# A change to a kernel

A Trainium2 kernel in raw Bass. Each change is traced through the code before it is run; then its result is given, and at the end why.

## The kernel

This version passes the check below. Parts that the changes do not touch are left out, as marked.

~~~python
from contextlib import ExitStack
import itertools
import math
import numpy as np
import concourse.bass as bass
from concourse import mybir
F32 = mybir.dt.float32
BF16 = mybir.dt.bfloat16
I32 = mybir.dt.int32
I16 = mybir.dt.int16
ALU = mybir.AluOpType
ACT = mybir.ActivationFunctionType
# ... lines 13 to 16 left out
SLOTS = 4
# ... lines 18 to 33 left out
def padded_edges(edges):
    return -(-edges // (SLOTS * HALF)) * SLOTS * HALF
# ... lines 36 to 46 left out
class Half:
    def __init__(self, rel, count, counter=None):
        self.rel, self.count, self.counter = rel, count, counter or Counter()
        self.slot, self.pair_slot, self.parity = rel % SLOTS, rel // 2 % 2, rel % 2
# ... lines 51 to 54 left out
    def number(self, scale=1, plus=0):
        return self.counter.value(SLOTS * scale, self.rel * scale + plus)
    def upto(self, back=0):
        return self.counter.value(SLOTS, self.rel + 1 - back)
    def pair_upto(self, back=0):
        return self.counter.value(SLOTS // 2, self.rel // 2 + 1 - back)
    def pair(self):
        return self.counter.value(SLOTS // 2, self.rel // 2)
    def uses(self, scale, back=0):
        return self.counter.value(scale, (self.rel // SLOTS + 1 - back) * scale)
# ... lines 65 to 67 left out
def all_halves(iterations, step, behind):
    count = iterations * SLOTS
    for n in range(count + behind):
        step(Half(n, count))
def for_halves(eng, iterations, step, behind, alone=()):
    count = iterations * SLOTS
    written = sorted(set(range(min(2, iterations))) | set(alone))
    for n, here in enumerate(written):
        for i in range(here * SLOTS, (here + 1) * SLOTS):
            step(Half(i, count))
        end = (written + [iterations])[n + 1]
        if end > here + 1:
            with eng.Fori(here + 1, end) as it:
                counter = Counter(eng, it, here + 1)
                for s in range(SLOTS):
# ... lines 83 to 86 left out
    def __init__(self, rel, tiles, rows, counter=None):
        self.rel, self.tiles, self.rows, self.counter = rel, tiles, rows, counter or Counter()
# ... lines 89 to 121 left out
class Rows:
    def __init__(self, layer, engine, chunk, start, apart, rows, halves):
        self.layer, self.engine, self.chunk = layer, engine, chunk
        self.start, self.apart, self.rows = start, apart, rows
        self.first = start + apart + 2
        self.count = (halves - 2 - self.first) // apart + 1
# ... lines 128 to 131 left out
    def iterations(self):
        return [(self.first + k * self.apart) // SLOTS for k in range(self.count)]
# ... lines 134 to 141 left out
def complete_after(edges, nodes, halves):
    whole = nodes // (UNIT_TILES * P)
    ends = [edges / HALF * math.sqrt((u + 1) * UNIT_TILES * P / nodes) for u in range(whole)]
    return [min(2 * math.ceil((e + 1.5) / 2), halves) for e in ends] + [halves]
def build(nc, x, src, dst, edge_attr, edge_weight, W_lin, Wf1, bf1, Wf2, bf2, Wm1, bm1, Wm2, bm2,
# ... lines 147 to 149 left out
    iterations = edges // (SLOTS * HALF)
    halves = iterations * SLOTS
    chunks = halves * HALF_CHUNKS
    pairs = halves // 2
# ... lines 154 to 157 left out
    complete = complete_after(edges, nodes, halves)
    early = [u for u in units if complete[u.rel] < halves]
# ... lines 160 to 165 left out
    row_halves = [Rows(0, "sp", 3, 16, 22, 12, halves),
                  Rows(0, "act", 2, 16, 32, 8, halves),
                  Rows(1, "sp", 3, 16, 18, 15, halves),
                  Rows(1, "act", 2, 16, 20, 13, halves)]
# ... lines 170 to 178 left out
    near_dram = nc.dram_tensor("near_lengths", (halves, HALF), F32).ap()
# ... lines 180 to 185 left out
    ident = sb("ident", [P, P])
# ... lines 187 to 215 left out
    bases = sb("bases", [1, halves], I32)
# ... lines 217 to 223 left out
    sent = sb("sent", [P, SLOTS, HALF_CHUNKS, P])
# ... lines 225 to 254 left out
    bank = [ctx.enter_context(nc.psum_tensor(f"bank{i}", [P, HALF], F32)) for i in range(8)]
    quads = [b[:, :].rearrange("p (j c) -> p j c", j=4) for b in bank]
    filtA = [bank[i] for i in (0, 1, 6, 7)]
    filtB = quads[2:4]
    filt1 = [quads[i] for i in (1, 2, 3, 6)]
# ... lines 260 to 299 left out
    def edge_sems(layer):
        by_dma = {"r_in": sems(f"L{layer}_r_in", 2), "landed": sems(f"L{layer}_landed", SLOTS)}
        own = (("squared", "basis", "capped", "exped", "logged", "soft"),
               ("act1", "filt2", "act2", "dots", "scaled", "dot", "ways"))[layer]
        return by_dma | {k: sem(f"L{layer}_{k}") for k in
                         ("filt1", "filt", "msg", "window", "added") + own}
# ... lines 306 to 313 left out
    def output_bank(u):
        return quads[0 if u is units[-1] else 7]
# ... lines 316 to 350 left out
    def _(pool):
        g = nc.gpsimd
        g.memset(ident[:], 0.0).then_inc(s_pool, 1)
        pool.wait_ge(s_pool, 1)
        g.affine_select(out=ident[:], in_=ident[:], compare_op=ALU.not_equal, fill=1.0, base=0,
# ... lines 356 to 393 left out
        def gather(sm, table, layer):
            for n in range(halves):
                if n >= SLOTS:
                    pool.wait_ge(sm["msg"], n - SLOTS + 1)
                for j in range(HALF_CHUNKS):
# ... lines 399 to 403 left out
                    pool.indirect_dma_start(sent[:, n % SLOTS, j, :], None, table,
                                            bass.IndirectOffsetOnAxis(pick, 0))\
                        .then_inc(sm["landed"][n % SLOTS], 16)
# ... lines 407 to 412 left out
    def _(sp):
# ... lines 414 to 463 left out
        def load_basis(h):
# ... lines 465 to 467 left out
            wait(sp, L0["filt1"], read)
# ... lines 469 to 499 left out
        for u in units:
# ... lines 501 to 507 left out
            if u.rel == len(units) - 3:
                sp.wait_ge(s_const, 8)
                sp.wait_ge(d_near, 16)
                load_basis(Half(0, halves))
        all_halves(iterations, move_basis, 2)
        def load_embedding(h):
# ... lines 514 to 516 left out
            wait(sp, L1["filt1"], h.pair_upto(2))
# ... lines 518 to 530 left out
        for n in range(SLOTS):
            load_embedding(Half(n, halves))
        store_units(units, s_rows, v_dram, table_rows, s_table)
        for n in range(SLOTS, halves):
            load_embedding(Half(n, halves))
# ... lines 536 to 540 left out
    def _(act):
# ... lines 542 to 552 left out
        def copy_product(sm, u):
# ... lines 554 to 556 left out
            a.activation(rows_out[slot][0:u.rows, 0:u.tiles, :],
                         quads[2 + u.slot][0:u.rows, 0:u.tiles, :], ACT.Copy)\
# ... lines 559 to 609 left out
        def place_rows(layer, sm, n):
            for r in rows_of_layer(layer):
# ... lines 612 to 615 left out
                wait(act, sm["msg"], n - SLOTS + 1)
                a.activation(sent[:, n % SLOTS, r.chunk, :], by_rows[r.engine][:, k % 2, :],
# ... lines 618 to 671 left out
        def layer1(h):
            place_rows(1, L1, h.rel - 2)
            if h.parity == 0 and h.real():
                g = h.pair_slot
                wait(act, L1["filt1"], h.pair_upto())
# ... lines 677 to 683 left out
                    wait(act, L1["filt"], b.upto(3))
                    a.activation(h2[:, g, :], bank[0][:], ACT.Silu, bias=b1_c)\
                        .then_inc(L1["act2"], 1)
            u = early_at(h.rel - 8)
            if u is not None:
                wait(act, dense1["moments"], u.upto())
                a.preload_act_table_set("natural_log_exp_and_others")
                root(dense1, u)
                a.preload_act_table_set("silu_and_others")
            own_rows(1, h, v_dram)
        all_halves(iterations, layer1, 1)
        a.preload_act_table_set("natural_log_exp_and_others")
        for u in late:
            root(dense1, u)
        all_roots(dense1_any)
    @block.tensor
    def _(pe):
        t_ = nc.tensor
        pe.wait_ge(s_ident, 1)
        pe.wait_ge(d_wlin, 16)
        t_.transpose(bank[6][:, 0:P], W_lin_sb[:], ident[:]).then_inc(s_wT, 1)
        turns = [0]
        def turn_rows(rows):
            if turns[0] >= 2:
                pe.wait_ge(s_turned, turns[0] - 1)
            for j, r in enumerate(rows):
                last = t_.transpose(quads[6 + turns[0] % 2][:, j, 0:pairs], r,
                                    ident[0:pairs, 0:pairs])
            last.then_inc(s_turn, 1)
            turns[0] += 1
        def turn_all(tile_rows):
            for j in range(0, pair_chunks, 4):
                turn_rows([tile_rows[:, (j + i) * P:(j + i + 1) * P] for i in range(4)])
        pe.wait_ge(s_wTc, 1)
        def turn_unit(sm, u):
            pe.wait_ge(d_x[u.rel // 2], 16 * min(2, len(units) - u.rel // 2 * 2))
            wait(pe, sm["copied"], u.upto(2))
            for t in range(u.tiles):
                last = t_.transpose(bank[u.slot][:, t * P:t * P + u.rows], row_tile(u, t),
                                    ident[0:u.rows, 0:u.rows])
            last.then_inc(sm["turned"], 1)
        def product_unit(sm, u, weight):
            wait(pe, sm["copied"], u.upto())
            wait(pe, sm["ready"], u.upto(2))
            for t in range(u.tiles):
                last = t_.matmul(quads[2 + u.slot][0:u.rows, t, :],
                                 unit_T[:, u.slot, t * P:t * P + u.rows], weight[:],
                                 start=True, stop=True)
            last.then_inc(sm["product"], 1)
        for u in units:
            turn_unit(table0, u)
            if u.rel >= 1:
                product_unit(table0, units[u.rel - 1], W_linT)
            if u.rel == 6:
                pe.wait_ge(s_dve, 1)
                turn_all(src_f)
        product_unit(table0, units[-1], W_linT)
        pe.wait_ge(s_dve, 3)
        turn_all(rel2)
        pe.wait_ge(s_fits, 1)
        pe.wait_ge(s_const, 1)
        pe.wait_ge(s_turned, 4)
        t_.matmul(bank[6][0:1, 0:1], fits_row[:], ones[0:pairs, :], start=True, stop=True)\
            .then_inc(s_flag, 1)
        def turn_ways(part):
            c, first = part // 2, part % 2 * 4
            if part == 0:
                pe.wait_ge(d_rows[3], 16)
            wait(pe, s_ways_copied, part)
            for j in range(first, first + 4):
                last = t_.transpose(quads[3][:, j - first, 0:pairs],
                                    attr[:, j * P * 3 + c:((j + 1) * P - 1) * 3 + c + 1:3],
                                    ident[0:pairs, 0:pairs])
            last.then_inc(s_ways_turned, 1)
        def bias_onto(out_bank, n_tiles, rows, which, start, stop):
            return t_.matmul(out_bank[0:rows, 0:n_tiles, :], ones_bf[0:3, 0:rows],
                             bias3[0:3, which:which + 1, :].broadcast_to([3, n_tiles, P]),
                             start=start, stop=stop, skip_group_check=True)
        def products(out_bank, n_tiles, rows, lhs, weight, start, stop):
            for j in range(n_tiles):
# ... lines 764 to 769 stand in the diff
            b = h.before(2)
            wait(pe, sm["added"], b.upto())
            ps = winps[p][:, :].rearrange("p (k n) -> p k n", n=WINDOW)
            for k in range(outputs):
                for j in range(HALF_CHUNKS):
                    last = t_.matmul(ps[:, k, :], msg[:, p, j, k * P:(k + 1) * P],
                                     onehot[:, p, j, :], start=(j == 0),
                                     stop=(j == HALF_CHUNKS - 1))
            last.then_inc(sm["window"], 1)
        def every_window(sm, ev, h, outputs):
            p = h.parity
            first = h.number(all_windows // 2)
            with pe.Fori(1, all_windows // 2 + 1) as i:
                use = pe.snap(i + first)
                wait(pe, sm["msg"], h.upto())
                for q in range(2):
                    ps = winps[q][:, :].rearrange("p (k n) -> p k n", n=WINDOW)
                    pe.wait_ge(ev["onehot"][q], use)
                    pe.wait_ge(ev["added"][q], use)
                    for k in range(outputs):
                        for j in range(HALF_CHUNKS):
                            last = t_.matmul(ps[:, k, :], msg[:, p, j, k * P:(k + 1) * P],
                                             onehot[:, q, j, :], start=(j == 0),
                                             stop=(j == HALF_CHUNKS - 1))
                    last.then_inc(ev["window"][q], 1)
        def after(h, k):
            return Half(h.rel + k, h.count, h.counter)
        def hidden0(h):
            o = after(h, 1)
            wait(pe, L0["basis"], h.pair_upto())
            b = o.before(SLOTS)
            wait(pe, L0["soft"], b.upto())
            for part in range(2):
                cs = slice(part * HALF // 2, (part + 1) * HALF // 2)
                for q in (h, o):
                    rows = slice(q.parity * SPREAD, q.parity * SPREAD + RADIAL)
                    last = t_.matmul(filtA[q.slot][:, cs], Wf1_sb[rows, :],
                                     basis[rows, q.pair_slot, cs], start=True, stop=True,
                                     skip_group_check=True)
                    if part == 1:
                        last.then_inc(L0["filt1"], 1)
        def filter0(h):
            p = h.parity
            b = h.before(1)
            wait(pe, L0["msg"], b.upto())
            wait(pe, L0["soft"], h.upto())
            products(filtB[0], HALF_CHUNKS, P, lambda j: hid[:, p, j * P:(j + 1) * P],
                     Wf2_sb[:], True, False)
            bias_onto(filtB[0], HALF_CHUNKS, P, 0, False, True).then_inc(L0["filt"], 1)
        def hidden1(h):
            g = h.pair_slot
            wait(pe, L1["r_in"][g], h.uses(16))
            b = h.before(2)
            wait(pe, L1["act2"], b.pair_upto())
            t_.matmul(bank[0][:, :], w0_sb[:], emb_in[:, g, :], start=True, stop=True)\
                .then_inc(L1["filt1"], 1)
        def second1(h):
            g = h.pair_slot
            wait(pe, L1["act1"], h.pair_upto())
            t_.matmul(bank[0][:, :], w1_sb[:], h1[:, g, :], start=True, stop=True)\
                .then_inc(L1["filt2"], 1)
        def filter1(h):
            o = after(h, 1)
            g = h.pair_slot
            b = o.before(SLOTS)
            wait(pe, L1["msg"], b.upto())
            wait(pe, L1["act2"], h.pair_upto())
            for j in range(HALF_CHUNKS):
                for q in (h, o):
                    rows = slice(q.parity * HIDDEN, (q.parity + 1) * HIDDEN)
                    t_.matmul(filt1[q.slot][:, j, :], h2[rows, g, j * P:(j + 1) * P],
                              w2_sb[rows, :], start=(j == 0), stop=False, skip_group_check=True)
            for q in (h, o):
                three = slice(q.parity * HIDDEN, q.parity * HIDDEN + 3)
                t_.matmul(filt1[q.slot], ones_bf[three, :],
                          bias3[three, 2:3, :].broadcast_to([3, HALF_CHUNKS, P]),
                          start=False, stop=True, skip_group_check=True).then_inc(L1["filt"], 1)
        def first_unit(sm, u, out_bank):
            wait(pe, L0["added"], complete[u.rel] if sm is dense0 else halves)
            t_.matmul(out_bank[:, 0:u.cols], Wm1_sb[:], sums[:, 0, unit_cols(u)],
                      start=True, stop=True).then_inc(sm["first"], 1)
        def features(out_quads, u):
            t_.matmul(out_quads[0:u.rows, 0:u.tiles, :], ident[0:u.rows, 0:u.rows],
                      x_sb[0:u.rows, u.rel * UNIT_TILES:u.rel * UNIT_TILES + u.tiles, :],
                      start=True, stop=False, skip_group_check=True)
        def ahead_of_second(u, out_quads):
            features(out_quads, u)
            bias_onto(out_quads, u.tiles, u.rows, 1, False, False)
        def second_unit(sm, u, out_quads):
            wait(pe, sm["hidden"], u.upto())
            products(out_quads, u.tiles, u.rows,
                     lambda t: unit_hid[u.slot][:, t * P:t * P + u.rows], Wm2_sb[:], False, True)\
                .then_inc(sm["second"], 1)
        def turn_new(sm, u, out_bank):
            wait(pe, sm["normed"], u.upto())
            for t in range(u.tiles):
                last = t_.transpose(out_bank[:, t * P:t * P + u.rows], row_tile(u, t),
                                    ident[0:u.rows, 0:u.rows])
            last.then_inc(sm["turned"], 1)
        def turn_tiles(u, out_bank):
            for t in range(u.tiles):
                pe.wait_ge(s_tiles, t + 1)
                last = t_.transpose(out_bank[:, t * P:t * P + u.rows], row_tile(u, t),
                                    ident[0:u.rows, 0:u.rows])
            last.then_inc(dense0["turned"], 1)
        def up_unit(sm, u, out_quads):
            wait(pe, sm["copied"], u.upto())
            pe.wait_ge(d_up, 16 * 21)
            for t in range(u.tiles):
                last = t_.matmul(out_quads[0:u.rows, t, :],
                                 unit_T[:, u.slot, t * P:t * P + u.rows], W_up_sb[:],
                                 start=True, stop=True)
            last.then_inc(sm["product"], 1)
        def layer0(h):
            if ways_at(h) is not None and ways_at(h) < 6:
                turn_ways(ways_at(h))
            if h.parity == 0 and h.real():
# ... lines 887 to 892 stand in the diff
                filter0(b)
            u = early_at(h.rel - 7)
            if u is not None:
                wait(pe, s_rows, u.upto(1))
                first_unit(dense0, u, bank[3])
            u = early_at(h.rel - 9)
            if u is not None:
                wait(pe, dense0["hidden"], u.upto())
                ahead_of_second(u, quads[3])
                second_unit(dense0, u, quads[3])
            u = early_at(h.rel - 11)
            if u is not None and u is not early[-1]:
                turn_new(dense0, u, bank[3])
            u = early_at(h.rel - 12)
            if u is not None and u is not early[-1]:
                up_unit(dense0, u, quads[3])
        def finish0():
            a, b, c = early[-1], late[0], late[1]
            turn_new(dense0, a, bank[3])
            first_unit(dense0, b, bank[0])
            first_unit(dense0, c, bank[1])
            up_unit(dense0, a, quads[3])
            ahead_of_second(b, quads[6])
# ... lines 916 to 923 stand in the diff
            for u in units:
                first_unit(dense0_any, u, bank[0])
                ahead_of_second(u, quads[6])
                second_unit(dense0_any, u, quads[6])
                wait(pe, dense0_any["saved"], u.upto())
            for u in units:
                turn_new(dense0_any, u, bank[0])
                up_unit(dense0_any, u, quads[6])
                wait(pe, s_rows, u.upto())
        def output_unit(sm, u, out_quads):
            if sm is dense1_any:
                pe.wait_ge(L1["added"], halves)
            if sm is dense1_any or u not in late:
                features(out_quads, u)
            wait(pe, L1["added"], complete[u.rel] if sm is dense1 else halves)
            pe.wait_ge(s_weights, 2)
            for t in range(u.tiles):
                first = (u.rel * UNIT_TILES + t) * P
                for k, w in enumerate((W_outA, W_outB)):
                    last = t_.matmul(out_quads[0:u.rows, t, :], sums[:, k, first:first + u.rows],
                                     w[:], start=False, stop=t == u.tiles - 1 and k == 1,
                                     skip_group_check=True)
            last.then_inc(sm["second"], 1)
        def outputs_any():
            for u in units:
                output_unit(dense1_any, u, quads[6])
                wait(pe, dense1_any["saved"], u.upto())
        def layer1(h):
            if h.parity == 0 and h.real():
                hidden1(h)
            b = h.before(1)
            if h.parity == 1 and b.real():
                second1(b)
            b = h.before(3)
            if b.parity == 0 and b.real():
                filter1(b)
            b = h.before(5)
            if b.real():
                if b.rel == halves - 1:
# ... lines 963 to 968 stand in the diff
                wait(pe, s_done, u.upto(1))
                output_unit(dense1, u, output_bank(u))
        def layer0_any(h):
            if ways_at(h) == 0:
                for part in range(6):
                    turn_ways(part)
            if h.parity == 0:
                hidden0(h)
            filter0(h)
            every_window(L0, every[0], h, 1)
        def layer1_any(h):
            if h.parity == 0:
                hidden1(h)
                second1(h)
                filter1(h)
            every_window(L1, every[1], h, 2)
        def tables_read(sm):
            pe.wait_ge(sm["ready"], last_unit + 1)
        tables_read(table0)
        pe.wait_ge(d_weights, 16 * 5)
        pe.wait_ge(d_bparts, 48)
        pe.wait_ge(s_flag, 2)
        flag = pe.value_load(sorted_flag[0:1, 0:1], min_val=0, max_val=1)
        with pe.If(flag):
            all_halves(iterations, layer0, 6)
            finish0()
        with pe.Else():
            pe.wait_ge(s_dve, 2)
            turn_all(dst_f[:, :])
            for_halves(pe, iterations, layer0_any, 0, range(2, 6))
            units_any()
        flag = pe.value_load(sorted_flag[0:1, 0:1], min_val=0, max_val=1)
        with pe.If(flag):
            all_halves(iterations, layer1, 5)
            for u in late:
                output_unit(dense1, u, output_bank(u))
        with pe.Else():
            for_halves(pe, iterations, layer1_any, 0)
            outputs_any()
    @block.vector
    def _(dve):
        v = nc.vector
        steps = [0]
        def then(ins):
            steps[0] += 1
            ins.then_inc(s_own, 1)
            dve.wait_ge(s_own, steps[0])
        turned = [0]
        def copy_turn(tile_T):
            for j in (0, 4):
                turned[0] += 1
                dve.wait_ge(s_turn, turned[0])
                v.tensor_copy(tile_T[:, :, j:j + 4].rearrange("p g j -> p j g"),
                              quads[6 + (turned[0] - 1) % 2][:, :, 0:pairs]).then_inc(s_turned, 1)
        for w_sb in (w0_sb, w1_sb, W_up_sb, W_outA, W_outB):
            last = v.memset(w_sb[:], 0.0)
        last.then_inc(s_blocks, 1)
        dve.wait_ge(d_rows[0], 16)
        v.tensor_copy(src_f, src_i[:]).then_inc(s_dve, 1)
        dve.wait_ge(d_rows[1], 16)
        v.tensor_copy(dst_f[:], dst_i[:]).then_inc(s_dve, 1)
        dve.wait_ge(s_dve, 2)
        d3 = dst_f[:, :].rearrange("g (a b) -> g a b", b=HALF)
        v.tensor_tensor(rel_f, d3, d3[:, :, 0:1].broadcast_to([pairs, 2, HALF]),
                        ALU.subtract).then_inc(s_dve, 1)
        dve.wait_ge(d_rows[2], 16)
        then(v.tensor_scalar(beyond, wt_rows, 1.0, FAR, ALU.is_gt, ALU.mult))
        v.scalar_tensor_tensor(out=wt_rows, in0=wt_rows, scalar=0.0, in1=beyond, op0=ALU.max,
                               op1=ALU.add).then_inc(s_near, 1)
        dve.wait_ge(s_const, 8)
        delta = np.float32(CUTOFF) / np.float32(RADIAL - 1)
        number = neg_centers
        then(v.tensor_scalar(pair_no[:], number[:], 0.0, None, ALU.add))
        then(v.tensor_scalar(pair_no[SPREAD:P, :], number[SPREAD:P, :], float(SPREAD), None,
                             ALU.add))
        then(v.tensor_scalar(is_radial[:], number[:], float(RADIAL), None, ALU.is_lt))
        then(v.tensor_scalar(is_bessel[:], number[:], float(RADIAL), None, ALU.is_ge))
        then(v.tensor_scalar(exp_bias[:], number[:], -float(RADIAL), -1.0 / (BESSEL - 1), ALU.add,
                             ALU.mult))
        then(v.tensor_tensor(exp_bias[:], exp_bias[:], is_bessel[:], ALU.mult))
# ... lines 1049 to 1103 left out
        def cap0(h):
# ... lines 1105 to 1107 left out
            wait(dve, L0["filt1"], h.upto())
# ... lines 1109 to 1118 left out
        def rows_there(layer, sm, h):
            last = h.counter.start * SLOTS + h.rel
            fewer = sum(len(chunks_by_rows(layer, n)) for n in range(h.slot, last + 1, SLOTS))
            wait(dve, sm["landed"][h.slot],
                 h.counter.value(64, (h.rel // SLOTS + 1) * 64 - 16 * fewer))
# ... lines 1124 to 1126 left out
        def msg0(h):
# ... lines 1128 to 1132 left out
            v.tensor_tensor(msg[:, p, :, 0:P], filtB[0], sent[:, h.slot], ALU.mult)\
                .then_inc(L0["msg"], 1)
        def msg1(h):
            p = h.parity
            filt = filt1[h.slot].rearrange("p j (i m) -> p j i m", m=MUL)
# ... lines 1138 to 1167 left out
        def loop_layer(step, lag):
# ... lines 1169 to 1175 left out
            count = iterations * SLOTS
            for first in range(-lag, count, SLOTS):
                values = load_bases(max(first, 0), min(first + SLOTS, count) - max(first, 0))
                for i in range(first, min(first + SLOTS, count)):
                    step(Half(i + lag, count), values[i - max(first, 0)] if i >= 0 else None)
        def copy_way(part):
            c, first = part // 2, part % 2 * 4
            dve.wait_ge(s_ways_turned, part + 1)
            v.tensor_copy(dirT[:, :, first:first + 4, c].rearrange("p g j -> p j g"),
                          quads[3][:, :, 0:pairs]).then_inc(s_ways_copied, 1)
# ... lines 1186 to 1256 left out
        def finish0():
# ... lines 1258 to 1262 left out
            copy_rows(dense0, a, quads[3])
# ... lines 1264 to 1268 left out
            statistics(dense0, b, quads[6])
            statistics(dense0, c, quads[7])
            dve.wait_ge(dense0["inverse"], b.rel + 1)
            for t in range(b.tiles):
                v.tensor_scalar(row_tile(b, t), quads[6][0:b.rows, t, :],
# ... lines 1274 to 1276 left out
            normed_unit(c, quads[7])
            copy_turned(dense0, b, bank[0])
            copy_turned(dense0, c, bank[1])
            copy_rows(dense0, b, quads[6])
            copy_rows(dense0, c, quads[7])
# ... lines 1282 to 1285 left out
        def units_any():
# ... lines 1287 to 1289 left out
            for u in units:
# ... lines 1291 to 1301 left out
                statistics(dense0_any, u, quads[6])
                save_unit(dense0_any, u, quads[6])
            dve.wait_ge(dense0_any["inverse"], 1)
            for u in units:
# ... lines 1306 to 1308 left out
                copy_rows(dense0_any, u, quads[6])
# ... lines 1310 to 1313 left out
        def outputs_any():
            dve.wait_ge(dense1["inverse"], len(units))
            for u in units:
                statistics(dense1_any, u, quads[6])
                save_unit(dense1_any, u, quads[6])
# ... lines 1319 to 1322 left out
        def layer0(h, base):
# ... lines 1324 to 1334 left out
            if b4.real():
                one_hots(b4, L0)
                if h.rel == halves + 3:
# ... lines 1338 to 1349 left out
            if u is not None:
                assert h.rel < halves + 3
# ... lines 1352 to 1354 left out
            if u is not None:
                statistics(dense0, u, quads[3])
            u = early_at(h.rel - 11)
            if u is not None:
                normed_unit(u, quads[3])
# ... lines 1360 to 1363 left out
            if u is not None and u is not early[-1]:
                copy_rows(dense0, u, quads[3])
# ... lines 1366 to 1495 left out
~~~

## The check

Each version is built for the chip and then run in the instruction-level simulator with its race detector on. The run must end, and the outputs must be finite and agree with the reference within bounds. A version can fail by a data race, a semaphore race, a deadlock, NaN or inf, wrong values, a read of memory that it has not written, or a refusal by the build. The simulator fills memory that was never written with NaN and refuses most reads of bytes that still belong to an earlier tile. The race detector takes semaphore waits and drains, with what follows from them, as order. Queue order serves between TensorE's matmuls and transposes, except in the row-tile case below; on another engine it does not order a compute instruction's write after an earlier compute instruction's read, whatever the distance. It also counts as data races, when nothing orders them, two engines on one PSUM bank and 32-partition quadrant, reads included; two matmuls from different row tiles of one tiling mode into one bank and quadrant; and two Pool instructions in which different Q7 cores both read or both write the same 16 partitions, the cores being counted from each operand's start partition. A wait on an engine's compute instruction covers its earlier compute instructions. Most reads of SBUF or PSUM bytes last written under another tensor's name are refused, padding included.

## Change 1, to the kernel above

~~~diff
--- before.py
+++ after.py
@@ -764,6 +764,9 @@
                 last = t_.matmul(out_bank[0:rows, j, :], lhs(j), weight, start=start and j == 0,
                                  stop=stop and j == n_tiles - 1, skip_group_check=True)
             return last
+        def idle_products(out_quads, n):
+            for i in range(n):
+                t_.matmul(out_quads[:, i % 4, :], ident[:], ident[:], start=True, stop=True)
         def window_sums(sm, h, outputs):
             p = h.parity
             wait(pe, sm["msg"], h.upto())
@@ -887,6 +890,8 @@
                 hidden0(h)
             b = h.before(5)
             if b.real():
+                if b.rel == halves - 1:
+                    idle_products(filtB[1], 10)
                 window_sums(L0, b, 1)
             b = h.before(3)
             if b.real():
@@ -916,8 +921,10 @@
             second_unit(dense0, b, quads[6])
             ahead_of_second(c, quads[7])
             second_unit(dense0, c, quads[7])
+            idle_products(filtB[1], 6)
             turn_tiles(b, bank[0])
             turn_new(dense0, c, bank[1])
+            idle_products(filtB[1], 2)
             up_unit(dense0, b, quads[6])
             up_unit(dense0, c, quads[7])
         def units_any():
@@ -963,6 +970,7 @@
                     wait(pe, s_done, len(early))
                     for u in late:
                         features(output_bank(u), u)
+                    idle_products(filt1[(halves - 2) % SLOTS], 7)
                 window_sums(L1, b, 2)
             u = early_at(h.rel - 6)
             if u is not None:
~~~

### Trace

1. Hunks in order.
   - (a) `idle_products(out_quads, n)`: n matmuls of `ident` by `ident` into `out_quads[:, i % 4, :]`, with no wait and no increment.
   - (b) `layer0`: ten of them into `filtB[1]` when `b.rel == halves - 1`, before `window_sums`.
   - (c) `finish0`: six into `filtB[1]` after `second_unit(dense0, c, quads[7])`, then two after `turn_new(dense0, c, bank[1])`.
   - (d) `layer1`: seven into `filt1[(halves - 2) % SLOTS]`, before the last `window_sums`.

2. Banks. `filtB = quads[2:4]`, so `filtB[1]` is `quads[3]`, bank 3. `halves = iterations * SLOTS`, so `(halves - 2) % 4 = 2`, and `filt1[2]` is `quads[3]` as well. Every added write lands in bank 3, in all four quadrants.

3. Operand legality. `ident` is `[P, P]` in SBUF, and the preamble's `pe.wait_ge(s_ident, 1)` orders its making. Each output is 128 fp32 columns inside one bank. `start=True` clears the bits of the whole bank, which matters only if a group is open there. The helper is legal.

4. Hunk (d), the last trip. `b = h.before(5)` with `b.rel = halves - 1` gives `h.rel = halves + 4`. Bank 3 held the filter of half `halves - 2`, written by `filter1` at `halves + 1`. Is its reader finished? At `h.rel = halves + 3` the queue ran `window_sums` for `halves - 2`, whose `wait(pe, sm["msg"], h.upto())` needs `msg` at `halves - 1`. The product of half `halves - 2` is therefore complete, and `msg1` is the reader of `filt1[h.slot]`. `output_bank` is bank 0 or 7. That line closes the layer 1 write.

5. Hunk (b): who else holds bank 3 in layer 0? For an early unit u with completion c, taking `early_at(n)` to find the unit complete at n (its body is left out), PE runs `first_unit(dense0, u, bank[3])` at `h.rel = c + 7`, and `second_unit(dense0, u, quads[3])` at c + 9. The Vector engine then runs `statistics(dense0, u, quads[3])` and, under `early_at(h.rel - 11)`, `normed_unit(u, quads[3])`. For `early[-1]` PE's next use is `turn_new(dense0, a, bank[3])` in `finish0`, which first waits on `normed`. That wait protects bank 3.

6. Where is c of `early[-1]`? `complete_after` rounds to even numbers. `finish0` uses two late units, and the excluding test `u is not early[-1]` under `h.rel - 11` has work to do only if c + 11 is at most halves + 5, so c at most halves - 6. Sizes are not printed. A trial of 100000 edges and 10000 nodes, if a unit holds 512 nodes, gives halves = 196 and units 0..19. Unit 18: 193.3 + 1.5 rounds to 196, late. Unit 17: 188.2 + 1.5 rounds to 190 = halves - 6, the last early one. This matches the two late units.

7. With c = halves - 6, PE writes the second product of a into bank 3 at `halves + 3`. At `halves + 4` the ten idle matmuls follow it. Does anything hold PE until `normed_unit(a)`? No printed wait stands between them: those in `window_sums` for `halves - 2` stand ahead of the second product itself, and the next `msg` wait stands after the idle products. `hidden0` and `filter0` are not real at that point. No wait on `normed` is met before `finish0`. With c = halves - 8 the reading of `normed_unit` comes at Vector step halves + 3, and the msg wait for half `halves - 2` may still fall short of it.

8. Consequence: PE writes bank 3 while the Vector engine has yet to read, or is reading, that product. The Trainium skill's PSUM page makes two engines on one bank and quadrant a collision unless a semaphore separates them. If the writes all come early, identity rows replace the product as well, so values would also be wrong.

9. Hunk (c), briefly. The six writes follow `up_unit(dense0, a, quads[3])`, read by `copy_rows(dense0, a, quads[3])`. PE has waited only on `hidden` of c. Whether that comes after the copy depends on lines 1264 to 1268, which are left out. The last two writes follow `wait(pe, sm["normed"], u.upto())` for c, issued after that copy on the Vector queue, so that wait covers it.

10. Ranking: the ten products in layer 0 come first, over a bank whose Vector readers nothing printed orders. The detector should report that before any value comparison. The remaining doubt is the exact c, since much smaller completions would leave bank 3 idle. The forecast is a data race on bank 3.

Verdict before the run: it fails with a data race (chance of passing: 17 in 100).

### Result

The version failed with a data race.

~~~text
PsumBankConflict: PSUM bank conflict (core 0): PE WRITE(bank3) and the earlier DVE READ(bank3) both use PSUM bank 3, partitions 0-31, and nothing orders them: the earlier instruction is DVE instruction #1232 and engine PE is only synchronized with DVE instructions through #1228.
Prior Instruction I-50066 : DVE BNStats out=[dt.float32@stats_set+18:[[48, 128], [1, 6]]] in=[dt.float32@bank3_set+384:[[512, 128], [1, 128]]]  update:S[den0_stats]++1
Current Instruction I-39724 :  PE Matmult out=[dt.float32@bank3_set:[[512, 128], [1, 128]]] in=[dt.float32@ident_set:[[128, 128], [1, 128]], dt.float32@ident_set:[[128, 128], [1, 128]]] start_tensor_calc=True stop_tensor_calc=True tile_size=(128, 128) tile_position=(0, 0) 
~~~

## Trying a fix

Steps 7 and 8 found this: PE's `bank3` matmul is hunk (b)'s first idle product; DVE #1232 is the `den0_stats` read at column 384, beyond #1228. A bank without pending readers is needed. Step 9's six products may share the slip: whether `hidden` covers `copy_rows` depends on left-out lines.

~~~diff
--- before.py
+++ after.py
@@ -892,5 +892,5 @@
             if b.real():
                 if b.rel == halves - 1:
-                    idle_products(filtB[1], 10)
+                    idle_products(quads[0], 10)
                 window_sums(L0, b, 1)
             b = h.before(3)
@@ -922,5 +922,5 @@
             ahead_of_second(c, quads[7])
             second_unit(dense0, c, quads[7])
-            idle_products(filtB[1], 6)
+            idle_products(filtB[0], 6)
             turn_tiles(b, bank[0])
             turn_new(dense0, c, bank[1])
~~~

The ten products now use bank 0, whose last layer 0 hidden product is past once `filter0` of the last half has waited on `soft`. The six use bank 2, whose reader `msg0` is covered by the last `msg` wait. Counts and waits stay unchanged. The final two remain in bank 3 behind `normed` of c. The remaining risk is a left-out reader of bank 0 or bank 2; the existing reuse of bank 0 by `first_unit` makes that unlikely there. Chance of passing: 88 in 100.

The patched version passed the check.

The pass confirms that the patched placements have no unordered reader; the patched version was not run on a chip. The patch cures the fault and keeps all ten and six products with no added wait. It does not test the six alone: that `hidden` leaves `copy_rows` uncovered was a guess at left-out lines, so their move may be a precaution. The last two stay in bank 3 behind `normed`.

## Why change 1 failed

The Trainium skill's PSUM page says a TensorE write and a VectorE read in one bank and quadrant at once raise `PSUM_COLLISION` and give wrong data; if the write came first it would also overwrite the product. Before the change, PE's next use of bank 3 for the last early unit was `turn_new(dense0, a, bank[3])`, which first does `wait(pe, sm["normed"], u.upto())`.

The trace in hindsight. Steps 5, 7 and 8 decided it. The result settles the doubt left in step 10: a DVE reader of bank 3 was indeed still unordered. Step 6 rested on left-out sizes and a trial of guessed ones, so its completion value is not established; the message prints none. Step 9 left the six products of `finish0` open because of left-out lines; no run shows whether they conflict by themselves. The patched version moves them to bank 2 and leaves the last two in bank 3, where it passed, as step 9 expected of those two.

To carry over. When filler matmuls are added to a PSUM bank, list every read and write of that bank by another engine and see that waits, direct or through what they cover, order each one before the first filler or after the last; see too that no product still to be read and no open accumulation group lies there; a bank named for one role (`filtB[1]`) may serve another (`quads[3]`).
